# A change to a kernel

A Trainium2 kernel in raw Bass. Each change is traced through the code before it is run; then its result is given, and at the end why.

## The inputs

From the reference program:

~~~python
kernel_name = 'mk_perceiver_d2_seqx_r8_6a43cc'
~~~

The reference program's inputs, by name, type and shape:

~~~text
x: float32 [32, 64, 128]
ctx_1024: float32 [32, 1601, 128]
mask_Bx1xSxS2_if1: int32 [32, 1, 64, 1601]
L0_xattn_Wq: float32 [128, 128]
L0_xattn_Wk: float32 [128, 128]
L0_xattn_Wv: float32 [128, 128]
L0_xattn_gru_wih: float32 [384, 128]
L0_xattn_gru_whh: float32 [384, 128]
L0_xattn_gru_bih: float32 [384]
L0_xattn_gru_bhh: float32 [384]
L0_xattn_slot_norm_w: float32 [128]
L0_xattn_input_norm_w: float32 [128]
L0_attn_q_proj: float32 [128, 32]
L0_attn_k_proj: float32 [128, 32]
L0_ffn_gate_weight: float32 [8, 128]
L0_ffn_ln_gamma: float32 [128]
L0_ffn_ln_beta: float32 [128]
L0_ffn_wi: float32 [8, 128, 512]
L0_ffn_wo: float32 [8, 512, 128]
L0_ffn_conf_w1: float32 [64, 128]
L0_ffn_conf_b1: float32 [64]
L0_ffn_conf_w2: float32 [1, 64]
L0_ffn_conf_b2: float32 [1]
L0_ffn_comp_w: float32 [1, 128]
L0_ffn_comp_b: float32 [1]
L1_xattn_Wq: float32 [128, 128]
L1_xattn_Wk: float32 [128, 128]
L1_xattn_Wv: float32 [128, 128]
L1_xattn_Wo: float32 [128, 128]
L1_xattn_bo: float32 [128]
L1_attn_Wq: float32 [128, 128]
L1_attn_Wk: float32 [128, 128]
L1_attn_Wv: float32 [128, 256]
L1_attn_Wg: float32 [128, 256]
L1_attn_Wo: float32 [256, 128]
L1_attn_g_norm_w: float32 [32]
L1_ffn_gate_w: float32 [128, 8]
L1_ffn_ew1: float32 [8, 128, 256]
L1_ffn_ew2: float32 [8, 128, 256]
L1_ffn_ew3: float32 [8, 256, 128]
L1_ffn_sw1: float32 [128, 256]
L1_ffn_sw2: float32 [128, 256]
L1_ffn_sw3: float32 [256, 128]
~~~

## The kernel

This version passes the check below. Parts that the changes do not touch are left out, as marked.

~~~python
import concourse.bass as bass
from concourse import mybir
from contextlib import ExitStack
fp32 = mybir.dt.float32
bf16 = mybir.dt.bfloat16
i32 = mybir.dt.int32
ALU = mybir.AluOpType
ACT = mybir.ActivationFunctionType
AX = mybir.AxisListType
B, S, D, M = 32, 64, 128, 1601
T = B * S // 128
NC_ = -(-M // 128)
# ... lines 13 to 15 left out
class Chain:
    def __init__(self, eng, sem, per_turn=0, turn=None):
        self.eng, self.sem, self.n, self.per_turn, self.turn = eng, sem, 0, per_turn, turn
    def __call__(self, instruction):
        self.n += 1
        instruction.then_inc(self.sem, 1)
        at = self.n if self.turn is None else self.turn * self.per_turn + self.n
        self.eng.wait_ge(self.sem, at)
# ... lines 24 to 27 left out
class Memory:
# ... lines 29 to 31 left out
    def sb(self, name, shape, dt=fp32):
        return self.ctx.enter_context(self.nc.sbuf_tensor(f"{self.tag}_{name}", shape, dt))
    def ps(self, name, shape=(128, 512), dt=fp32):
        return self.ctx.enter_context(self.nc.psum_tensor(f"{self.tag}_{name}", list(shape), dt))
    def sem(self, name):
        self.sems.append(self.nc.alloc_semaphore(f"{self.tag}_{name}"))
        return self.sems[-1]
# ... lines 39 to 41 left out
class NormSems:
    def __init__(self, m):
        self.variance, self.rstd, self.shift = m.sem("ln_variance"), m.sem("ln_rstd"), m.sem("ln_shift")
        self.normed_dve, self.normed_act, self.transposed = m.sem("ln_normed_dve"), m.sem("ln_normed_act"), m.sem("ln_transposed")
        self.xnt_dve, self.xnt_act = m.sem("ln_xnt_dve"), m.sem("ln_xnt_act")
# ... lines 47 to 96 left out
def norm_block(nc, c, tag, fetch):
    with ExitStack() as ctx:
# ... lines 99 to 101 left out
        s, own = NormSems(m), m.sem("dve_own")
# ... lines 103 to 122 left out
def setup_stage(nc, c, p, keys):
    with ExitStack() as ctx:
# ... lines 125 to 130 left out
        loaded, x_loaded, zeroed, wk_scaled, folded = (m.sem(n) for n in ("loaded", "x_loaded", "zeroed", "wk_scaled", "folded"))
        own = m.sem("dve_own")
        loads = [(wq, p["L0_xattn_Wq"]), (wk, p["L0_xattn_Wk"]), (wv, p["L0_xattn_Wv"]), (wih, p["wihT"]),
                 (c.whhT, p["whhT"]), (bih, p["bih3"]), (bhh, p["bhh3"]), (ws, p["ws_col"]), (wp, p["wp_col"])]
        with nc.Block() as block:
            @block.sync
            def _(sp):
# ... lines 138 to 141 left out
                for l in range(4):
                    sp.wait_ge(keys.zeroed, l + 1)
# ... lines 144 to 148 left out
            def _(pool):
                nc.gpsimd.memset(c.ones[:, :], 1.0)
                nc.gpsimd.memset(c.half[:, :], -0.5)
                nc.gpsimd.memset(c.ident[:, :], 0.0).then_inc(zeroed, 1)
                pool.wait_ge(zeroed, 1)
                nc.gpsimd.affine_select(out=c.ident[:, :], in_=c.ident[:, :], compare_op=ALU.not_equal, fill=1.0,
                                        base=0, pattern=[[-1, 128]], channel_multiplier=1).then_inc(zeroed, 1)
                pool.wait_ge(zeroed, 2)
            @block.vector
            def _(dve):
# ... lines 159 to 167 left out
                nc.vector.tensor_scalar(c.mq[:, :], mq_ps[:, 0:128], ws[:, 0:1], float(D) ** -0.5, ALU.mult, ALU.mult)
# ... lines 169 to 174 left out
class SlotKeys:
    def __init__(self, nc, m, ctx_dram, ctxT_dram):
        self.nc, self.ctx_dram, self.ctxT_dram = nc, ctx_dram, ctxT_dram
        self.pn = [[m.sb(f"pn{l}{b}", [128, NC_, D + 1]) for b in range(2)] for l in range(4)]
        self.pT = [[m.sb(f"ctxT{l}{b}", [128, NC_ * 128]) for b in range(2)] for l in range(4)]
        self.rows_loaded = [[m.sem(f"ctx_loaded{l}{b}") for b in range(2)] for l in range(4)]
        self.turned_loaded = [m.sem(f"ctxT_loaded{l}") for l in range(4)]
        self.zeroed = m.sem("zeroed")
    def clear(self, dve):
        for l in range(4):
            for b in range(2):
                self.nc.vector.memset(self.pT[l][b][:, M:NC_ * 128], 0.0)
                last = self.nc.vector.memset(self.pn[l][b][:, FULL, 0:D], 0.0)
            last.then_inc(self.zeroed, 1)
# ... lines 189 to 191 left out
    def load_rows(self, sp, p, l):
        for b in range(2):
            rows = self.ctx_dram[2 * p + b, :, :]
            sp.dma_start(self.pn[l][b][:, 0:FULL, 0:D], rows[0:128 * FULL, :].rearrange("(c p) d -> p c d", p=128)).then_inc(self.rows_loaded[l][b], 16)
            sp.dma_start(self.pn[l][b][0:TAIL, FULL, 0:D], rows[128 * FULL:M, :]).then_inc(self.rows_loaded[l][b], 16)
def slot_attention_stage(nc, c, keys):
    R, L, NB = 3, 4, 2
# ... lines 199 to 201 left out
    with ExitStack() as ctx:
# ... lines 203 to 206 left out
        col = [[m.sb(f"col{l}{b}", [128, 3, NC_]) for b in range(NB)] for l in range(L)]
        sq = [m.sb(f"ctx_sq{b}", [128, NC_, D]) for b in range(NB)]
# ... lines 209 to 217 left out
        squared, meansq, rstd, normed, slots_in, out_turned, added = (m.sem(n) for n in (
            "ctx_squared", "ctx_meansq", "ctx_rstd", "ctx_norms", "slots_in", "out_turned", "x_added"))
        (sl_sq, q_nat, sl_meansq, sl_rstd, q_scaled, q_turned, q_ready, scored, centred, scaled, exped, slot_sum, weight, attn,
         summed, u_inv, u_scaled, u_turned, u_ready, gates, rz, n_in, n_out, slots) = (m.sem(n) for n in (
# ... lines 222 to 224 left out
        own = m.sem("dve_own")
# ... lines 226 to 240 left out
        with nc.Block() as block:
# ... lines 242 to 250 left out
            def _(pool):
                def norms(p, l, b):
# ... lines 253 to 255 left out
                    nc.gpsimd.tensor_tensor(pn[l][b][:, :, D:D + 1], ms[l][b][:, 1, :].unsqueeze(2), ms[l][b][:, 2, :].unsqueeze(2), ALU.mult).then_inc(normed, 1)
# ... lines 257 to 265 left out
                def weigh(s, b):
                    l = s % L
                    pool.wait_ge(slot_sum, NB * s + b + 1)
                    nc.gpsimd.tensor_tensor(col[l][b][:, 2, :], col[l][b][:, 1, :], ms[l][b][:, 2, :], ALU.mult).then_inc(weight, 1)
                    pool.wait_ge(weight, NB * s + b + 1)
                    nc.gpsimd.tensor_tensor(e[l][b][:, :, :], e[l][b][:, :, :], bc(col[l][b][:, 2, :], S), ALU.mult).then_inc(attn, 1)
# ... lines 272 to 285 left out
            def _(act):
                def prepare(p, l, b):
# ... lines 288 to 290 left out
                    nc.scalar.activation(sq[b][:, :, :], pn[l][b][:, :, 0:D], ACT.Square).then_inc(squared, 1)
# ... lines 292 to 303 left out
                def scale_update(t):
                    act.wait_ge(u_inv, t + 1)
                    nc.scalar.activation(un[:, :], U[t % 2][:, 0:D], ACT.Copy, scale=sc[t % L][:, 3:4]).then_inc(u_scaled, 1)
# ... lines 307 to 316 left out
                act.wait_ge(slots_in, 1)
# ... lines 318 to 323 left out
                for s in range(STEPS + 3):
# ... lines 325 to 335 left out
                    if ahead and round_of(s + 1) == 0:
                        act.wait_ge(slots_in, pair_of(s + 1) + 1)
# ... lines 338 to 350 left out
            def _(dve):
                def prepare(p, l, b, link):
                    dve.wait_ge(squared, turn_of[p, b])
                    link(nc.vector.tensor_reduce(out=ms[l][b][:, 0, :], in_=sq[b][:, :, :], op=ALU.add, axis=AX.X))
                    nc.vector.tensor_scalar(ms[l][b][:, 1, :], ms[l][b][:, 0, :], 1.0 / D, EPS, ALU.mult, ALU.add).then_inc(meansq, 1)
                def begin(s):
                    p = pair_of(s)
                    nc.vector.tensor_copy(slots_of(s)[:, :], c.XNT[:, 128 * p:128 * p + 128]).then_inc(slots_in, 1)
                def centre(s, b, link):
# ... lines 360 to 362 left out
                    link(nc.vector.tensor_reduce(out=col[l][b][:, 0, :], in_=view, op=ALU.max, axis=AX.X))
                    nc.vector.tensor_tensor(e[l][b][:, :, :], view, bc(col[l][b][:, 0, :], S), ALU.subtract).then_inc(centred, 1)
                def total(s, b, link):
                    l = s % L
                    dve.wait_ge(exped, NB * s + b + 1)
                    link(nc.vector.tensor_reduce(out=col[l][b][:, 0, :], in_=e[l][b][:, :, :], op=ALU.add, axis=AX.X))
                    nc.vector.reciprocal(col[l][b][:, 1, :], col[l][b][:, 0, :]).then_inc(slot_sum, 1)
                def finish(t):
                    p = pair_of(t)
                    dve.wait_ge(out_turned, p + 1)
                    nc.vector.tensor_tensor(c.X[:, p, :], G[:, 0:128], c.X[:, p, :], ALU.add).then_inc(added, 1)
                def query(s):
                    dve.wait_ge(q_nat, s + 1)
                    nc.vector.tensor_scalar(sc[s % L][:, 0:1], QB[:, 128:129], 1.0 / D, EPS, ALU.mult, ALU.add).then_inc(sl_meansq, 1)
                def invert(t, link):
                    g = t % L
                    dve.wait_ge(summed, t + 1)
                    link(nc.vector.tensor_scalar(sc[g][:, 2:3], U[t % 2][:, D:D + 1], EPS, None, ALU.add))
# ... lines 381 to 423 left out
            def _(pe):
# ... lines 425 to 436 left out
                def sums(s):
# ... lines 438 to 443 left out
                    for ch in range(NC_):
                        h = 128 if ch < FULL else TAIL
                        for b in range(NB):
                            last = nc.tensor.matmul(U[s % 2][S * b:S * b + S, 0:D + 1], e[l][b][0:h, ch, :],
# ... lines 448 to 452 left out
                def gate(t):
                    pe.wait_ge(u_ready, t + 1)
                    if t > 0:
                        pe.wait_ge(n_in, t)
                        if round_of(t - 1) == R - 1:
                            pe.wait_ge(added, pair_of(t - 1) + 1)
# ... lines 459 to 484 left out
                    if 0 <= t < STEPS:
                        turn_update(t)
                    if v >= 0 and round_of(v) == R - 1:
                        turn_out(v)
                    if 1 <= s <= STEPS:
                        sums(s - 1)
                    if ahead:
                        flip_query(s + 1)
                    if 0 <= t < STEPS:
                        gate(t)
def linear_attention_stage(nc, c, p):
    E = 32
    with ExitStack() as ctx:
        m = Memory(nc, ctx, "la")
        wq, wk = m.sb("wq", [128, E]), m.sb("wk", [128, E])
        qe, ke, kv = m.sb("q_expT", [E, T * 128]), m.sb("k_exp", [128, T, E]), m.sb("kv", [E, B, D + 1])
        z = m.sb("z", [128, 2, T])
        loaded, q_mm, q_exp, k_mm, k_exp, kv_mm, kv_out, num_mm, ones_set, done = (m.sem(n) for n in (
            "loaded", "q_projected", "q_exp", "k_projected", "k_exp", "kv_summed", "kv_copied", "numerators", "ones_set", "added"))
        own = m.sem("dve_own")
        def fetch(sp):
            sp.dma_start(wq[:, :], p["L0_attn_q_proj"]).then_inc(loaded, 16)
            sp.dma_start(wk[:, :], p["L0_attn_k_proj"]).then_inc(loaded, 16)
        norm_block(nc, c, "n1", fetch)
        bank = [m.ps(f"bank{q}") for q in range(8)]
        PER = 3
        SETS = [(t, min(PER, T - t)) for t in range(0, T, PER)]
        with nc.Block() as block:
            @block.tensor
            def _(pe):
                pe.wait_ge(loaded, 32)
                for t in range(T):
                    last = nc.tensor.matmul(bank[4][:, E * t:E * t + E], c.XNT[:, 128 * t:128 * t + 128], wk[:, :], start=True, stop=True)
                last.then_inc(k_mm, 1)
                for q in range(4):
                    nc.tensor.matmul(bank[q][0:E, :], wq[:, :], c.XNT[:, 512 * q:512 * q + 512], start=True, stop=True).then_inc(q_mm, 1)
                pe.wait_ge(k_exp, 1)
                for b in range(B):
                    q, h, o = 2 * (b // 8) + b % 2, 64 * (b % 2), 128 * (b // 2 % 4)
                    if q < 4 and b % 8 < 2:
                        pe.wait_ge(q_exp, q + 1)
                    last = nc.tensor.matmul(bank[q][0:E, o:o + 128], ke[h:h + 64, b // 2, :],
                                            c.XN[h:h + 64, b // 2, :], start=True, stop=True)
                    if b % 8 >= 6:
                        last.then_inc(kv_mm, 1)
                for n, (t0, k) in enumerate(SETS):
                    pe.wait_ge(kv_out, 9)
                    for t in range(t0, t0 + k):
                        for b in (2 * t, 2 * t + 1):
                            h, o = 64 * (b % 2), (D + 1) * (t - t0)
                            last = nc.tensor.matmul(bank[n][h:h + 64, o:o + D + 1], qe[:, 64 * b:64 * b + 64], kv[:, b, :], start=True, stop=True)
                    last.then_inc(num_mm, 1)
            @block.scalar
            def _(act):
                act.wait_ge(k_mm, 1)
                nc.scalar.activation(ke[:, :, :], bank[4][:, 0:T * E].rearrange("p (t e) -> p t e", e=E), ACT.Exp).then_inc(k_exp, 1)
                for q in range(4):
                    act.wait_ge(q_mm, q + 1)
                    nc.scalar.activation(qe[:, 512 * q:512 * q + 512], bank[q][0:E, :], ACT.Exp).then_inc(q_exp, 1)
            @block.vector
            def _(dve):
                link = Chain(dve, own)
                nc.vector.memset(kv[:, :, D:D + 1], 1.0).then_inc(kv_out, 1)
                for q in range(8):
                    dve.wait_ge(kv_mm, q + 1)
                    b0 = 8 * (q // 2) + q % 2
                    nc.vector.tensor_copy(kv[:, b0:b0 + 7:2, 0:D], bank[q][0:E, :].rearrange("p (b d) -> p b d", d=D)).then_inc(kv_out, 1)
                for n, (t0, k) in enumerate(SETS):
                    dve.wait_ge(num_mm, n + 1)
                    sums = bank[n][:, 0:k * (D + 1)].rearrange("p (t d) -> p t d", d=D + 1)[:, :, D]
                    link(nc.vector.tensor_scalar(z[:, 0, t0:t0 + k], sums, 1e-8, None, ALU.add))
                    link(nc.vector.reciprocal(z[:, 1, t0:t0 + k], z[:, 0, t0:t0 + k]))
                    for t in range(t0, t0 + k):
                        o = (D + 1) * (t - t0)
                        last = nc.vector.scalar_tensor_tensor(out=c.X[:, t, :], in0=bank[n][:, o:o + D], scalar=z[:, 1, t:t + 1],
                                                              in1=c.X[:, t, :], op0=ALU.mult, op1=ALU.add)
                last.then_inc(done, 1)
def capacity_moe_stage(nc, c, p):
    X8, I, CAP = 8, 512, 256
    J, SL = I // 128, CAP // 128
# ... lines 565 to 571 stand in the diff
        tokT = m.sb("tokT", [128, T * 128])
# ... lines 573 to 611 stand in the diff
                nc.gpsimd.iota(rev[:, :], pattern=[[-1, X8]], base=X8, channel_multiplier=0, allow_small_or_imprecise_dtypes=True)
                nc.gpsimd.iota(offs[:, :], pattern=[[CAP, X8]], base=0, channel_multiplier=0, allow_small_or_imprecise_dtypes=True).then_inc(const, 1)
# ... lines 614 to 631 stand in the diff
                dve.wait_ge(zeroed, 32)
                norm_dve(nc, dve, link, c.XN, TK, norm, s)
                dve.wait_ge(loaded, 32)
                for q in range(4):
                    dve.wait_ge(s.transposed, q + 1)
                    nc.vector.tensor_scalar(tokT[:, 512 * q:512 * q + 512], bank[q][:, :], ln[:, 0:1], ln[:, 1:2], ALU.mult, ALU.add).then_inc(s.xnt_dve, 1)
                dve.wait_ge(logit, 1)
                dve.wait_ge(const, 2)
                link(nc.vector.tensor_copy(lg[:, :, :], bank[4][:, 0:T * X8].rearrange("p (t e) -> p t e", e=X8)))
                link(nc.vector.tensor_reduce(out=col[:, 0, :], in_=lg[:, :, :], op=ALU.max, axis=AX.X))
                link(nc.vector.tensor_tensor(w1[:, :, :], lg[:, :, :], bc(col[:, 0, :], X8), ALU.subtract))
                nc.vector.tensor_scalar(w2[:, :, :], w1[:, :, :], 0.0, None, ALU.is_equal).then_inc(chose, 1)
                dve.wait_ge(chose, 1)
                rev_all = rev[:, :].unsqueeze(1).to_broadcast([128, T, X8])
                link(nc.vector.tensor_tensor(w2[:, :, :], w2[:, :, :], rev_all, ALU.mult))
                link(nc.vector.tensor_reduce(out=col[:, 1, :], in_=w2[:, :, :], op=ALU.max, axis=AX.X))
                nc.vector.tensor_tensor(oh[:, :, :], w2[:, :, :], bc(col[:, 1, :], X8), ALU.is_equal).then_inc(chose, 1)
                dve.wait_ge(expd, 1)
                link(nc.vector.tensor_reduce(out=col[:, 2, :], in_=w1[:, :, :], op=ALU.add, axis=AX.X))
                link(nc.vector.reciprocal(col[:, 3, :], col[:, 2, :]))
                dve.wait_ge(ranked, 1)
                src, dst = w1, w2
                link(nc.vector.memset(src[:, 0:1, :], 0.0))
                link(nc.vector.tensor_copy(src[:, 1:T, :], bank[5][:, 128:128 + (T - 1) * X8].rearrange("p (t e) -> p t e", e=X8)))
                k = 1
                while k < T:
                    nc.vector.tensor_copy(dst[:, 0:k, :], src[:, 0:k, :])
                    link(nc.vector.tensor_tensor(dst[:, k:T, :], src[:, k:T, :], src[:, 0:T - k, :], ALU.add))
                    src, dst, k = dst, src, 2 * k
                link(nc.vector.tensor_tensor(dst[:, :, :], bank[5][:, 0:128].rearrange("p (t e) -> p t e", e=X8), src[:, :, :], ALU.add))
                link(nc.vector.tensor_tensor(dst[:, :, :], dst[:, :, :], oh[:, :, :], ALU.mult))
                link(nc.vector.tensor_reduce(out=col[:, 4, :], in_=dst[:, :, :], op=ALU.add, axis=AX.X))
                link(nc.vector.tensor_scalar(col[:, 5, :], col[:, 4, :], float(CAP), None, ALU.is_lt))
                link(nc.vector.tensor_tensor(col[:, 3, :], col[:, 3, :], col[:, 5, :], ALU.mult))
                link(nc.vector.tensor_tensor(src[:, :, :], oh[:, :, :], offs[:, :].unsqueeze(1).to_broadcast([128, T, X8]), ALU.mult))
                link(nc.vector.tensor_reduce(out=col[:, 6, :], in_=src[:, :, :], op=ALU.add, axis=AX.X))
# ... lines 668 to 686 stand in the diff
            @block.scalar
            def _(act):
                act.wait_ge(zeroed, 32)
                norm_act(nc, act, c.XN, TK, norm, s)
                act.wait_ge(chose, 1)
                nc.scalar.activation(w1[:, :, :], w1[:, :, :], ACT.Exp).then_inc(expd, 1)
                for e in range(X8):
                    for j in range(J):
                        n = J * e + j
                        act.wait_ge(up, n + 1)
                        if e >= 2 and j == 0:
                            act.wait_ge(down, e - 1)
                        nc.scalar.activation(H[e % 2][:, j, :], bank[n % 4][:, 0:CAP], ACT.Gelu).then_inc(act_out, 1)
            @block.tensor
            def _(pe):
                transpose_pe(nc, pe, TK, bank, c.ident, s)
                pe.wait_ge(s.xnt_dve, 4)
                for t in range(T):
                    last = nc.tensor.matmul(bank[4][:, X8 * t:X8 * t + X8], tokT[:, 128 * t:128 * t + 128], gw[:, :], start=True, stop=True)
                last.then_inc(logit, 1)
                pe.wait_ge(chose, 2)
                oh2 = oh[:, :, :].rearrange("p t e -> p (t e)")
                nc.tensor.matmul(bank[5][:, 0:128], before[:, :], oh2, start=True, stop=True)
                nc.tensor.matmul(bank[5][:, 128:256], c.ones[:, :], oh2, start=True, stop=True).then_inc(ranked, 1)
                pe.wait_ge(back, 16)
                for q in range(4):
                    for j in range(4):
                        last = nc.tensor.transpose(bank[q][:, 128 * j:128 * j + 128], DS[:, 4 * q + j, :], c.ident[:, :])
                    last.then_inc(turned, 1)
                pe.wait_ge(w_loaded, 32)
                pe.wait_ge(dt_out, 4)
                for e in range(X8):
                    for j in range(J):
                        n = J * e + j
                        if n >= 4:
                            pe.wait_ge(act_out, n - 3)
                        nc.tensor.matmul(bank[n % 4][:, 0:CAP], wi[:, e, 128 * j:128 * j + 128], DT[:, CAP * e:CAP * e + CAP],
                                         start=True, stop=True).then_inc(up, 1)
                    pe.wait_ge(act_out, J * e + J)
                    if e >= 2:
                        pe.wait_ge(eo, e - 1)
                    for k in range(SL):
                        for j in range(J):
                            last = nc.tensor.matmul(bank[6 + e % 2][:, D * k:D * k + D], H[e % 2][:, j, 128 * k:128 * k + 128], wo[:, e, j, :],
                                                    start=(j == 0), stop=(j == J - 1))
                    last.then_inc(down, 1)
def masked_attention_stage(nc, c, p):
    H, DH, MASKED = 16, 8, -1e30
    NP, F = H // 2, 2 * DH
    PARTS_Q, PARTS_K = (0, 0, 1, 1, 0, 2), (0, 1, 0, 1, 2, 0)
    ROWS = F * len(PARTS_Q)
    PIECES = [(512 * w, min(512, M - 512 * w)) for w in range(4)]
    K_AT, V_AT = (0, 3, 6, 9), (7, 9, 11, 13)
    TURN_ROWS, FIRST = 3, 6
    WEIGH_AT = {FIRST + 5: (0, 1, 2, 3), FIRST + 9: (4, 5, 6, 7), FIRST + 14: (8, 9, 10, 11, 12)}
    SUMS_AT = FIRST + 14 - 16 + 1
    OUT1, OUT2 = 8, 12
    NE = 8
    STACKED = 16 * len(PARTS_K)
    with ExitStack() as ctx:
        m = Memory(nc, ctx, "ma")
        wq, wk, wv, wo, bo = (m.sb(n, [128, 128]) for n in ("wq", "wk", "wv", "wo", "bo"))
        QT = OT = c.XN[:, :, :].rearrange("p t d -> p (t d)")
        cT = [m.sb(f"ctxT{k}", [128, M]) for k in range(2)]
        KP, KR = m.sb("k_parts", [128, 3, M], bf16), m.sb("k_rest", [128, M])
        KF = [m.sb(f"k_stack{k}", [128, NP * M], bf16) for k in range(2)]
        KS = [flat[:, :].rearrange("p (n m) -> p n m", n=NP) for flat in KF]
        QR = m.sb("q_stack", [ROWS, NP, B * S], bf16)
        Q = [m.sb(f"q_blocks{k}", [128, NP, 2 * S], bf16) for k in range(2)]
        V = [m.sb(f"v{k}", [128, NC_, NP, F + 1]) for k in range(2)]
        mraw = m.sb("mask_raw", [128, M], i32)
        mb = [m.sb(f"mask_bias{k}", [128, M], bf16) for k in range(2)]
        masked = [m.sb(f"masked_scores{k}", [128, 512], bf16) for k in range(2)]
        ET = [m.sb(f"eT{k}", [128, 512]) for k in range(NE)]
        mx = m.sb("mx", [128, 4, 4])
        mw = m.sb("max_terms", [128, 4, 4])
        mp = mw[:, :, :].rearrange("p j t -> p (j t)").bitcast(bf16).rearrange("p (j t h) -> p j t h", j=4, h=2)[:, :, 1:4, 1]
        Osb, On, rden, acc = m.sb("sums_sb", [128, 256]), m.sb("out_norm", [128, 128]), m.sb("rden", [128, NP]), m.sb("acc", [128, S])
        blk2, blkq, eye2 = m.sb("blk2", [128, 2]), m.sb("blkq", [128, 2]), m.sb("eye2", [128, S])
        identb, eyes = m.sb("identb", [128, 128], bf16), m.sb("eyes", [128, 8, S], bf16)
        Qparts = KF[1][:, 0:3 * B * S].rearrange("p (t q) -> p t q", t=3)
        (w_loaded, const, q_mm, q_out, q_rest, q_split, q_stacked, mask_ready, q_ready, scored, maxed, max_ready, rows_mm, rows_ready,
         scored2, exped, weighed, o_read, o_turned, o_normed, o_back, o_done, projected, kh_out, k_out, split, v_out,
         out_mm, added, mask_loaded, bank_zero) = (m.sem(n) for n in (
            "w_loaded", "const", "q_projected", "q_scaled", "q_rest", "q_split", "q_stacked", "mask_ready", "q_ready", "scored", "maxed",
            "max_ready", "max_rows_mm", "max_rows", "scoredT", "exped", "weighed", "o_read", "o_turned", "o_normed",
            "o_back", "o_done", "projected", "kh_out", "k_out", "k_split", "v_out", "out_projected", "added", "mask_loaded", "bank_zero"))
        pool_own, ones_set = m.sem("pool_own"), m.sem("ones_set")
        ctx_loaded = [m.sem(f"ctx_loaded{k}") for k in range(2)]
        stacked = [m.sem(f"k_stacked{a}") for a in range(2)]
        own = m.sem("dve_own")
        UNITS = 2 * B
        def chunks_at(u, r):
            for back in (1, 2):
                ch = r + 16 * (back - 1) - FIRST
                if 0 <= u - back < UNITS and 0 <= ch < NC_:
                    yield u - back, ch
        def weighed_at(u, r):
            for back in (1, 2):
                if 0 <= u - back < UNITS:
                    for ch in WEIGH_AT.get(r + 16 * (back - 1), ()):
                        yield u - back, ch
# ... lines 789 to 791 left out
        def load_ctx(sp, b, k):
            sp.dma_start(cT[k][:, :], p["ctxT"][bass.ds(b, 1), :, :].rearrange("a d m -> (a d) m")).then_inc(ctx_loaded[k], 16)
        def load_mask(sp, b):
            rows = p["mask"][bass.ds(b, 1), :, :].rearrange("a s m -> (a s) m")
            for h in range(2):
                sp.dma_start(mraw[64 * h:64 * h + 64, :], rows).then_inc(mask_loaded, 16)
# ... lines 798 to 807 left out
        OB, PB, MB = m.ps("sums"), m.ps("proj"), m.ps("misc")
        with nc.Block() as block:
# ... lines 810 to 818 left out
            def _(pool):
# ... lines 820 to 822 left out
                nc.gpsimd.memset(eye2[:, :], 0.0).then_inc(const, 1)
# ... lines 824 to 826 left out
                for dst, k, step, base in fills:
                    pool.wait_ge(const, n)
                    nc.gpsimd.affine_select(out=dst[:, :], in_=dst[:, :], compare_op=ALU.not_equal, fill=1.0, base=-base,
                                            pattern=[[-step, k]], channel_multiplier=1).then_inc(const, 1)
                    n += 1
                half_rows = DH * len(PARTS_K)
                pool.wait_ge(const, n)
                nc.gpsimd.affine_select(out=blkq[:, :], in_=blkq[:, :], compare_op=ALU.is_gt, fill=0.0, base=1,
                                        pattern=[[-half_rows, 2]], channel_multiplier=1).then_inc(const, 1)
                pool.wait_ge(const, n + 1)
                nc.gpsimd.affine_select(out=blkq[:, :], in_=blkq[:, :], compare_op=ALU.is_gt, fill=0.0, base=half_rows,
                                        pattern=[[half_rows, 2]], channel_multiplier=-1).then_inc(const, 1)
                pool.wait_ge(const, n + 2)
                nc.gpsimd.tensor_copy(eyes[0:S, :, :], eye2[0:S, :].unsqueeze(1).to_broadcast([S, 8, S])).then_inc(const, 1)
                nc.gpsimd.tensor_copy(identb[:, :], c.ident[:, :]).then_inc(const, 1)
# ... lines 842 to 847 left out
            def _(act):
                for q in range(4):
                    act.wait_ge(q_mm, q + 1)
                    nc.scalar.activation(QT[:, 512 * q:512 * q + 512], (S1 + S2)[q][:, :], ACT.Copy, scale=float(DH) ** -0.5).then_inc(q_out, 1)
# ... lines 852 to 866 left out
        with nc.Block() as block:
# ... lines 868 to 891 left out
            def _(pool):
# ... lines 893 to 897 left out
                def prepare(b, k):
# ... lines 899 to 902 left out
                    q = QR[:, :, bass.ds(64 * b, S)].unsqueeze(2).to_broadcast([ROWS, NP, 2, S])
# ... lines 904 to 995 left out
            def _(dve):
# ... lines 997 to 1000 left out
                def slot(u, link):
# ... lines 1002 to 1004 left out
                    for r in range(16):
# ... lines 1006 to 1013 left out
                        if a == 1 and b >= 1 and r == OUT1:
                            dve.wait_ge(o_turned, b)
                            turned = MB[:, 0:256].rearrange("p (n f) -> p n f", f=32)
                            link(nc.vector.reciprocal(rden[:, :], turned[:, :, F]))
                            nc.vector.tensor_tensor(On[:, :].rearrange("p (n f) -> p n f", f=F), turned[:, :, 0:F], bc(rden[:, :], F), ALU.mult).then_inc(o_normed, 1)
# ... lines 1019 to 1023 left out
                    if u < UNITS:
                        dve.wait_ge(maxed, 16 * u + 16)
                        nc.vector.tensor_reduce(out=mw[:, :, 0], in_=mx[:, :, :], op=ALU.max, axis=AX.X)
                        link(nc.vector.tensor_reduce(out=mp[:, :, 0], in_=mx[:, :, :], op=ALU.max, axis=AX.X, negate=True))
                        with nc.allow_low_precision(reason="the three parts of the maximum are bf16, their sums fp32"):
                            link(nc.vector.tensor_reduce(out=mp[:, :, 1], in_=mw[:, :, 0:2], op=ALU.add, axis=AX.X, negate=True))
                            nc.vector.tensor_reduce(out=mp[:, :, 2], in_=mw[:, :, 0:3], op=ALU.add, axis=AX.X, negate=True).then_inc(max_ready, 1)
# ... lines 1031 to 1036 left out
            def _(act):
# ... lines 1038 to 1051 left out
                def rows(v):
# ... lines 1053 to 1065 left out
                def slot(u):
                    b, a = u // 2, u % 2
                    for r in range(16):
# ... lines 1069 to 1072 left out
                        if 1 <= u <= UNITS and r == TURN_ROWS:
                            rows(u - 1)
# ... lines 1075 to 1084 left out
        with nc.Block() as block:
# ... lines 1086 to 1092 left out
            def _(dve):
                nc.vector.tensor_tensor(c.X[:, :, :], c.X[:, :, :], bo[:, :].unsqueeze(1).to_broadcast([128, T, D]), ALU.add).then_inc(added, 1)
                dve.wait_ge(added, 1)
                for q in range(4):
                    dve.wait_ge(out_mm, q + 1)
                    nc.vector.tensor_tensor(c.X[:, 4 * q:4 * q + 4, :], (S1 + S2)[q][:, :].rearrange("p (t d) -> p t d", d=D), c.X[:, 4 * q:4 * q + 4, :], ALU.add).then_inc(added, 1)
def retention_stage(nc, c, p):
    NH, DQ, DV = 8, 16, 32
    HH, NG = 2, 4
    with ExitStack() as ctx:
# ... lines 1103 to 1113 left out
        (loaded, qk_mm, roped, blocked, vg_mm, v_out, g_act, g_out, s_mm, p_out, o_mm, o_sq, o_ms, o_rs, o_done, t_mm, t_act, y_mm, added, own, half_set) = (
            m.sem(n) for n in ("loaded", "qk_projected", "roped", "q_blocked", "vg_projected", "v_out", "gate_tanh", "gate_out", "scored", "decayed",
                               "o_summed", "o_squared", "o_meansq", "o_rstd", "o_done", "turned", "turned_out", "y_projected", "added", "dve_own", "half_set"))
# ... lines 1117 to 1199 left out
        with nc.Block() as block:
# ... lines 1201 to 1224 left out
            def _(dve):
# ... lines 1226 to 1228 left out
                for n in range(4):
                    part = slice(4 * NH * n, 4 * NH * n + 4 * NH)
                    dve.wait_ge(o_sq, 2 * n + 2)
                    link(nc.vector.tensor_reduce(out=ms[:, 0, part], in_=sq[:, 1024 * n:1024 * n + 1024].rearrange("p (h d) -> p h d", d=DV), op=ALU.add, axis=AX.X))
# ... lines 1233 to 1240 left out
        with nc.Block() as block:
# ... lines 1242 to 1263 left out
            def _(dve):
                for q in range(4):
                    dve.wait_ge(y_mm, q + 1)
                    xs = c.X[:, 4 * q:4 * q + 4, :]
                    nc.vector.tensor_tensor(xs, bank[4 + q][:, :].rearrange("p (t d) -> p t d", d=D), xs, ALU.add).then_inc(added, 1)
def top2_moe_stage(nc, c, p):
    X8, H = 8, 256
    J, Q = H // 128, 4
    N = X8 + 1
    with ExitStack() as ctx:
        m = Memory(nc, ctx, "tm")
        w1, w2, w3 = m.sb("w1", [128, N, H]), m.sb("w2", [128, N, H]), m.sb("w3", [128, N, J, D])
        gw = m.sb("gate", [128, X8])
        lg, a1, a2, o1, o2 = (m.sb(n, [128, T, X8]) for n in ("logits", "work1", "work2", "first", "second"))
        col, wt = m.sb("col", [128, 8, T]), m.sb("weights", [128, T, N])
        rev = m.sb("rev", [128, X8])
        SIL = [m.sb(f"silu{k}", [128, 512]) for k in range(3)]
        G = [m.sb(f"hidden{k}", [128, J, 512]) for k in range(3)]
        g_loaded, w_loaded, rev_set, logit, expd, shifted, weighed, up, silu, gated, down, added, own = (m.sem(n) for n in (
            "g_loaded", "w_loaded", "rev_set", "logits", "exp", "shifted", "weighed", "up", "silu", "gated", "down", "added", "dve_own"))
        def fetch(sp):
            sp.dma_start(gw[:, :], p["gate1"]).then_inc(g_loaded, 16)
            for e in range(N):
                src = [p[n][e] for n in ("ew1", "ew2", "ew3")] if e < X8 else [p[n] for n in ("sw1", "sw2", "sw3")]
# ... lines 1288 to 1292 left out
        with nc.Block() as block:
            @block.gpsimd
            def _(pool):
                nc.gpsimd.iota(rev[:, :], pattern=[[-1, X8]], base=X8, channel_multiplier=0, allow_small_or_imprecise_dtypes=True).then_inc(rev_set, 1)
            @block.tensor
            def _(pe):
                pe.wait_ge(g_loaded, 16)
                for t in range(T):
                    last = nc.tensor.matmul(bank[6][:, X8 * t:X8 * t + X8], c.XNT[:, 128 * t:128 * t + 128], gw[:, :], start=True, stop=True)
                last.then_inc(logit, 1)
                def rise(e, q):
                    for j in range(J):
# ... lines 1305 to 1309 left out
                        last.then_inc(up, 1)
                def fall(e, q):
                    n = e * Q + q
                    pe.wait_ge(gated, J * n + J)
                    if n >= 2:
                        pe.wait_ge(added, n - 1)
# ... lines 1316 to 1321 left out
                    last.then_inc(down, 1)
# ... lines 1323 to 1332 left out
            def _(act):
                act.wait_ge(shifted, 1)
                nc.scalar.activation(col[:, 3, :], col[:, 2, :], ACT.Exp).then_inc(expd, 1)
                for n in range(N * Q * J):
                    act.wait_ge(up, n + 1)
# ... lines 1338 to 1341 left out
            def _(dve):
                link = Chain(dve, own)
                rev_all = rev[:, :].unsqueeze(1).to_broadcast([128, T, X8])
                dve.wait_ge(logit, 1)
                link(nc.vector.tensor_copy(lg[:, :, :], bank[6][:, 0:T * X8].rearrange("p (t e) -> p t e", e=X8)))
                dve.wait_ge(rev_set, 1)
                def best(src, top, onehot):
                    link(nc.vector.tensor_reduce(out=col[:, top, :], in_=src, op=ALU.max, axis=AX.X))
                    link(nc.vector.tensor_tensor(a1[:, :, :], src, bc(col[:, top, :], X8), ALU.is_equal))
                    link(nc.vector.tensor_tensor(a1[:, :, :], a1[:, :, :], rev_all, ALU.mult))
                    link(nc.vector.tensor_reduce(out=col[:, 7, :], in_=a1[:, :, :], op=ALU.max, axis=AX.X))
                    link(nc.vector.tensor_tensor(onehot, a1[:, :, :], bc(col[:, 7, :], X8), ALU.is_equal))
# ... lines 1354 to 1357 left out
                nc.vector.tensor_tensor(col[:, 2, :], col[:, 1, :], col[:, 0, :], ALU.subtract).then_inc(shifted, 1)
                dve.wait_ge(expd, 1)
                link(nc.vector.tensor_scalar(col[:, 4, :], col[:, 3, :], 1.0, None, ALU.add))
                link(nc.vector.reciprocal(col[:, 5, :], col[:, 4, :]))
                link(nc.vector.tensor_tensor(col[:, 6, :], col[:, 5, :], col[:, 3, :], ALU.mult))
                nc.vector.tensor_tensor(o1[:, :, :], o1[:, :, :], bc(col[:, 5, :], X8), ALU.mult)
                link(nc.vector.tensor_tensor(o2[:, :, :], o2[:, :, :], bc(col[:, 6, :], X8), ALU.mult))
                nc.vector.tensor_tensor(wt[:, :, 0:X8], o1[:, :, :], o2[:, :, :], ALU.add)
                nc.vector.memset(wt[:, :, X8:N], 1.0).then_inc(weighed, 1)
# ... lines 1367 to 1372 left out
                def collect(e, q):
                    n = e * Q + q
                    dve.wait_ge(down, n + 1)
# ... lines 1376 to 1378 left out
                    last.then_inc(added, 1)
                    if n >= 1:
                        dve.wait_ge(added, n)
# ... lines 1382 to 1390 left out
def store_stage(nc, c, out):
    with ExitStack() as ctx:
        m = Memory(nc, ctx, "st")
        stored = m.sem("stored")
        with nc.Block() as block:
            @block.sync
            def _(sp):
                sp.dma_start(out.rearrange("b s d -> (b s) d").rearrange("(t p) d -> p t d", p=128), c.X[:, :, :]).then_inc(stored, 16)
                sp.wait_ge(stored, 16)
def perceiver(nc, p, out):
    with ExitStack() as ctx:
        m = Memory(nc, ctx, "c")
        c = Common()
        c.X, c.XN, c.XNT = m.sb("X", [128, T, D]), m.sb("XN", [128, T, D]), m.sb("XNT", [128, T * 128])
# ... lines 1405 to 1417 left out
def rotary_tables(np):
# ... lines 1419 to 1427 left out
    head = (row[:, None] // DQ % 2 == np.arange(2)[None, :]) * float(DQ) ** -0.5
# ... lines 1429 to 1431 left out
def by_feature(w):
    return w.T.reshape(D, 2, 4, D // 8).transpose(0, 1, 3, 2).reshape(D, D)
def kernel(**inputs):
# ... lines 1435 to 1460 left out
    for name, v in laid.items():
        v = np.ascontiguousarray(v)
        arrays["in_" + name] = v
        p[name] = nc.dram_tensor("in_" + name, v.shape, mybir.dt.from_np(v.dtype), kind="ExternalInput").ap()
    out = nc.dram_tensor("out", (B, S, D), fp32, kind="ExternalOutput").ap()
# ... lines 1466 to 1468 left out
~~~

## The check

Each version is built for the chip and then run in the instruction-level simulator with its race detector on. The run must end, and the outputs must be finite and agree with the reference within bounds. A version can fail by a data race, a semaphore race, a deadlock, NaN or inf, wrong values, a read of memory that it has not written, or a refusal by the build. The simulator fills memory that was never written with NaN and refuses most reads of bytes that still belong to an earlier tile.

## Change 1, to the kernel above

~~~diff
--- before.py
+++ after.py
@@ -565,7 +565,8 @@
     TRASH = X8 * CAP
     with ExitStack() as ctx:
         m = Memory(nc, ctx, "cm")
-        TK, DS, DT = m.sb("tokens", [128, T, D]), m.sb("dispatched", [128, T, D]), m.sb("dispatchedT", [128, T * 128])
+        TKI, DSI, DT = m.sb("tokens", [128, T, D + 1]), m.sb("dispatched", [128, T, D + 1]), m.sb("dispatchedT", [128, T * 128])
+        TK, DS = TKI[:, :, 0:D], DSI[:, :, 0:D]
         wi, wo = m.sb("wi", [128, X8, I]), m.sb("wo", [128, X8, J, D])
         H = [m.sb(f"hidden{k}", [128, J, CAP]) for k in range(2)]
         gw, ln = m.sb("gateT", [128, X8]), m.sb("ln", [128, 2])
@@ -573,39 +574,37 @@
         before, rev, offs = m.sb("before", [128, 128]), m.sb("rev", [128, X8]), m.sb("offs", [128, X8])
         lg, w1, w2, oh = (m.sb(n, [128, T, X8]) for n in ("logits", "work1", "work2", "onehot"))
         col = m.sb("col", [128, 8, T])
-        idx, gidx = m.sb("idx", [128, T], i32), m.sb("gather_idx", [128, T], i32)
-        zrow, trash = m.sb("zrow", [128, D]), m.sb("trash_row", [128, T])
+        idx, home = m.sb("idx", [128, T], i32), m.sb("home_idx", [128, T], i32)
+        trash = m.sb("trash_row", [128, T])
         norm = NormTiles(m)
-        slots_dram = nc.dram_tensor("slots_in", (TRASH + 128 * T, D), fp32, kind="Internal").ap()
-        eout_dram = nc.dram_tensor("slots_out", (TRASH + 128, D), fp32, kind="Internal").ap()
+        slots_dram = nc.dram_tensor("slots_in", (TRASH + 128 * T, D + 1), fp32, kind="Internal").ap()
+        home_dram = nc.dram_tensor("tokens_out", (128 * T + TRASH, D), fp32, kind="Internal").ap()
         s, own = NormSems(m), m.sem("dve_own")
         loaded, w_loaded, const, zero, zeroed, logit, expd, chose, ranked, routed = (m.sem(n) for n in (
             "loaded", "w_loaded", "const", "zero", "zeroed", "logits", "exp", "chosen", "ranks", "routed"))
-        sent, back, turned, dt_out, up, act_out, down, eo, eo_out, got, added, trashed, dve_up = (m.sem(n) for n in (
-            "sent", "back", "turned", "dispT", "up", "hidden", "down", "expert_rows", "stored", "gathered", "added", "trashed", "dve_up"))
+        sent, back, turned, dt_out, up, act_out, down, eo, returned, homed, added = (m.sem(n) for n in (
+            "sent", "back", "turned", "dispT", "up", "hidden", "down", "expert_rows", "returned", "homed", "added"))
+        got = [m.sem(f"got{n}") for n in range(4)]
         def fetch(sp):
             sp.dma_start(gw[:, :], p["gateT0"]).then_inc(loaded, 16)
             sp.dma_start(ln[:, :], p["ln_cols"]).then_inc(loaded, 16)
             sp.wait_ge(zero, 2)
-            sp.dma_start(slots_dram[0:TRASH, :].rearrange("(t p) d -> p t d", p=128), TK[:, :, :]).then_inc(zeroed, 16)
-            sp.dma_start(eout_dram[TRASH:TRASH + 128, :], zrow[:, :]).then_inc(zeroed, 16)
+            sp.dma_start(slots_dram[0:TRASH, :].rearrange("(t p) d -> p t d", p=128), TKI[:, :, :]).then_inc(zeroed, 16)
+            sp.dma_start(home_dram[0:128 * T, :].rearrange("(t p) d -> p t d", p=128), TK[:, :, :]).then_inc(zeroed, 16)
             sp.dma_start(wi[:, :, :], p["wi"].rearrange("e h i -> h e i")).then_inc(w_loaded, 16)
             sp.dma_start(wo[:, :, :, :], p["wo"].rearrange("e (j i) h -> i e j h", i=128)).then_inc(w_loaded, 16)
         nc.gpsimd.memset(TK[:, :, :], 0.0).then_inc(zero, 1)
-        nc.gpsimd.memset(zrow[:, :], 0.0).then_inc(zero, 1)
+        nc.gpsimd.iota(TKI[:, :, D], pattern=[[128, T]], base=128 * T, channel_multiplier=1, allow_small_or_imprecise_dtypes=True).then_inc(zero, 1)
         norm_block(nc, c, "n2", fetch)
         bank = [m.ps(f"bank{q}") for q in range(8)]
         with nc.Block() as block:
             @block.sync
             def _(sp):
                 sp.wait_ge(sent, 16 * T)
-                sp.dma_start(DS[:, :, :], slots_dram[0:TRASH, :].rearrange("(t p) d -> p t d", p=128)).then_inc(back, 16)
-                for e in range(X8):
-                    sp.wait_ge(eo, e + 1)
-                    rows = eout_dram[CAP * e:CAP * e + CAP, :].rearrange("(t p) d -> p t d", p=128)
-                    sp.dma_start(rows, DS[:, SL * e:SL * e + SL, :]).then_inc(eo_out, 16)
-                sp.wait_ge(eo_out, 16 * X8)
-                sp.wait_ge(zeroed, 32)
+                sp.dma_start(DSI[:, :, :], slots_dram[0:TRASH, :].rearrange("(t p) d -> p t d", p=128)).then_inc(back, 16)
+                sp.wait_ge(returned, 16 * T)
+                for n in range(4):
+                    sp.dma_start(TK[:, 4 * n:4 * n + 4, :], home_dram[512 * n:512 * n + 512, :].rearrange("(t p) d -> p t d", p=128)).then_inc(got[n], 16)
             @block.gpsimd
             def _(pool):
                 nc.gpsimd.iota(trash[:, :], pattern=[[128, T]], base=TRASH, channel_multiplier=1, allow_small_or_imprecise_dtypes=True)
@@ -614,18 +613,22 @@
                 nc.gpsimd.affine_select(out=before[:, :], in_=c.ones[:, :], compare_op=ALU.is_gt, fill=0.0,
                                         base=0, pattern=[[1, 128]], channel_multiplier=-1).then_inc(const, 1)
                 norm_pool(nc, pool, c.half, norm, s)
+                pool.wait_ge(zeroed, 32)
+                nc.gpsimd.iota(TKI[:, :, D], pattern=[[128, T]], base=0, channel_multiplier=1, allow_small_or_imprecise_dtypes=True).then_inc(const, 1)
+                pool.wait_ge(const, 3)
                 pool.wait_ge(routed, 1)
-                pool.wait_ge(zeroed, 32)
                 pool.wait_ge(s.normed_act, 4)
                 for t in range(T):
                     nc.gpsimd.indirect_dma_start(out=slots_dram, out_offset=bass.IndirectOffsetOnAxis(ap=idx[:, t:t + 1], axis=0),
-                                                 in_=TK[:, t, :], in_offset=None).then_inc(sent, 16)
-                pool.wait_ge(eo_out, 16 * X8)
+                                                 in_=TKI[:, t, :], in_offset=None).then_inc(sent, 16)
                 pool.wait_ge(sent, 16 * T)
-                for t in range(T):
-                    nc.gpsimd.indirect_dma_start(out=TK[:, t, :], out_offset=None, in_=eout_dram,
-                                                 in_offset=bass.IndirectOffsetOnAxis(ap=gidx[:, t:t + 1], axis=0)).then_inc(got, 16)
-                pool.wait_ge(got, 16 * T)
+                pool.wait_ge(homed, 1)
+                for e in range(X8):
+                    pool.wait_ge(eo, e + 1)
+                    for k in range(SL * e, SL * e + SL):
+                        nc.gpsimd.indirect_dma_start(out=home_dram, out_offset=bass.IndirectOffsetOnAxis(ap=home[:, k:k + 1], axis=0),
+                                                     in_=DS[:, k, :], in_offset=None).then_inc(returned, 16)
+                pool.wait_ge(returned, 16 * T)
             @block.vector
             def _(dve):
                 link = Chain(dve, own)
@@ -668,19 +671,18 @@
                 link(nc.vector.tensor_tensor(col[:, 6, :], col[:, 6, :], col[:, 4, :], ALU.add))
                 link(nc.vector.tensor_tensor(col[:, 0, :], col[:, 6, :], trash[:, :], ALU.subtract))
                 link(nc.vector.tensor_tensor(col[:, 0, :], col[:, 0, :], col[:, 5, :], ALU.mult))
-                nc.vector.tensor_tensor(idx[:, :], col[:, 0, :], trash[:, :], ALU.add)
-                link(nc.vector.tensor_scalar(col[:, 1, :], col[:, 6, :], -float(TRASH), None, ALU.add))
-                link(nc.vector.tensor_tensor(col[:, 1, :], col[:, 1, :], col[:, 5, :], ALU.mult))
-                nc.vector.tensor_scalar(gidx[:, :], col[:, 1, :], float(TRASH), None, ALU.add).then_inc(routed, 1)
+                nc.vector.tensor_tensor(idx[:, :], col[:, 0, :], trash[:, :], ALU.add).then_inc(routed, 1)
                 link(nc.vector.tensor_tensor(c.X[:, :, :], c.X[:, :, :], c.XN[:, :, :], ALU.add))
                 for q in range(4):
                     dve.wait_ge(turned, q + 1)
                     nc.vector.tensor_scalar(DT[:, 512 * q:512 * q + 512], bank[q][:, :], ln[:, 0:1], ln[:, 1:2], ALU.mult, ALU.add).then_inc(dt_out, 1)
+                nc.vector.tensor_copy(home[:, :], DSI[:, :, D]).then_inc(homed, 1)
                 for e in range(X8):
                     dve.wait_ge(down, e + 1)
                     nc.vector.tensor_copy(DS[:, SL * e:SL * e + SL, :], bank[6 + e % 2][:, 0:SL * D].rearrange("p (t d) -> p t d", d=D)).then_inc(eo, 1)
-                dve.wait_ge(got, 16 * T)
                 for t in range(T):
+                    if t % 4 == 0:
+                        dve.wait_ge(got[t // 4], 16)
                     last = nc.vector.scalar_tensor_tensor(out=c.X[:, t, :], in0=TK[:, t, :], scalar=col[:, 3, t:t + 1], in1=c.X[:, t, :],
                                                           op0=ALU.mult, op1=ALU.add)
                 last.then_inc(added, 1)
~~~

### Trace

1. The diff, hunk by hunk.
 - Tiles: `TKI`, `DSI` are [128, T, D + 1]; `TK`, `DS` become views of columns 0:D. `gidx` becomes `home`; `zrow` goes.
 - DRAM: `slots_dram` rows widen to 129; `eout_dram` gives way to `home_dram` (2048 + 2048 rows of 128).
 - Semaphores: `eo_out`, `trashed`, `dve_up`, single `got` out; `returned`, `homed`, four `got[n]` in.
 - `fetch`: both zeroing DMAs change source or target. The `zrow` memset becomes an iota on column D.
 - sync: the eight expert stores become four loads of `home_dram` into `TK`.
 - gpsimd: a second iota on column D, sends 129 wide, the gather replaced by 16 scatters to `home_dram`.
 - vector: the `gidx` arithmetic goes, a copy to `home` arrives, one `got` wait becomes four.

2. Sizes. T = 32·64/128 = 16, TRASH = 8·256 = 2048. Each of the two tiles grows by 16·4 = 64 bytes per partition, and `zrow` returned 512, so SBUF use falls. Semaphores: 13 names become 11 plus 4, two more; `masked_attention_stage` names more than thirty in one stage, so this count is no new peak.

3. Initial contents of column D. The first iota gives 2048 + 128t + p, in `TKI[:, :, D]`; the memset covers columns 0:D. The bytes are disjoint, so no wait between them is needed. `sp.wait_ge(zero, 2)` needs both increments. The DMA to `slots_dram[0:TRASH]` puts row 128t + p at value 2048 + 128t + p: slot s carries 2048 + s. Slot 0 holds 2048, slot 1000 holds 3048, slot 2047 holds 4095. All fit below the 4096 rows of `home_dram`. The second DMA sends zeros from `TK` to `home_dram[0:2048]`. Neither leaves an unwritten byte in its source.

4. Can the second iota overwrite column D while the zeroing DMA reads it? `pool.wait_ge(zeroed, 32)` stands directly before it, and only those two DMAs increment `zeroed`, 16 each; 32 means both landed. Value becomes 128t + p. Then `pool.wait_ge(const, 3)`: the printed increments are one by the `offs` iota, one by `affine_select`, one here, all from Pool. DVE's `wait_ge(const, 2)` still means the first two, since the third is issued later, after the norm work and a DMA wait, on the same engine. PE reads `before` after `chose` 2, which DVE reaches past `const` 2. Closed.

5. Column D against the norm writers. ACT and DVE may be writing `TK` while Pool writes column D. Rows of 129 floats: token t occupies elements 129t to 129t + 127, the index 129t + 128. No shared byte. The bodies of `norm_dve`, `norm_act` and `transpose_pe` are left out; the calls hand them the same three-dimensional shape with unit inner step.

6. Sends. For t = 0, 7, 15, `TKI[:, t, :]` is 129 wide, as are the destination rows. Writers: ACT through `s.normed_act` 4, DVE through `routed` (after its norm and the `s.transposed` waits), Pool through `const` 3. `idx` now carries `.then_inc(routed, 1)` itself; its input `col[:, 0, :]` is closed by the preceding `link`. A kept token lands at its slot below 2048; a dropped one at its own trash row from 2048 to 4095. The Trainium skill's DMA page demands unique indices within one DMA; slot ranks are distinct and trash rows are per token, so they are.

7. Does `home` hold the right numbers? SP loads `DSI` after `sent` reaches 256. PE waits `back` 16, transposes, raises `turned`; DVE waits `turned` 4 before the copy, so the load precedes the copy through PE. A used slot gives the token's row 0..2047, an unused one 2048 + s. fp32 to i32 is exact here. Within any scatter k, 128 slots hold distinct rows, and the sets across k are disjoint as well. No row is written twice.

8. Expert output. DVE overwrites `DS` after `down` e + 1; `turned` 4 ended PE's reads, and column D is outside the view. Pool waits `homed` 1 and `eo` e + 1, then scatters k = 2e, 2e + 1: e = 0 gives 0, 1; e = 4 gives 8, 9; e = 7 gives 14, 15. SL = 2, `DS` writes match. Zeroing of `home_dram` finished before (`zeroed` 32). The removed `eo_out` waits guarded the store to DRAM; that store is gone.

9. Return. `sp.wait_ge(returned, 16 * T)` is 256 = 16 scatters × 16, the full count, which the skill's DMA page requires before data is trusted. SP then writes `TK[:, 4n:4n+4, :]`. Earlier readers of `TK`: PE's transposes, ended before `routed`; sends, ended by SP's own `sent` wait; zeroing DMAs, ended earlier. Each load has a private `got[n]`, and DVE waits 16 at t = 0, 4, 8, 12 before reading those four rows. Partial counts cannot mix.

10. Could the order cycle? SP waits `returned`, from Pool; Pool waits `homed` and `eo`, from DVE; DVE waits `turned` and `down`, from PE; PE waits `back`, `dt_out`, `act_out`, `eo`. PE's `eo` wait is e − 1, satisfied by earlier copies. DVE reaches `got` only after all eight `eo`. SP issues `back` before its `returned` wait. No loop.

11. Values. A dropped token reads its zero row and `col[:, 3, :]` was multiplied by the zero flag, so it contributes 0. Unused slots contain zeros, pass through finite experts, and end in rows never reloaded. `home_dram` 0..2047 is all initialised; `slots_dram` trash rows are never read.

12. Weighing: no fault follows from the printed lines. The riskiest new access is the scatter through `home`, whose indices travel through column D; `const` 3, `back`/`turned` and `homed` close it. A smaller doubt is Pool's strided column written beside `TK` rows, disjoint by byte. The forecast is that the version passes.

Verdict before the run: it passes the check (chance of passing: 85 in 100).

### Result

The version passed the check. It also gave the right result on a Trainium2 chip.

## Why change 1 passed

A near version failed with a data race:

~~~text
RaceCondition: Single-core race (core 0)
WRITE(tokens_out) without proper synchronization with prior op WRITE(tokens_out) that updates cm_returned to 16, but this WRITE only waited on cm_returned >= 0 since its last clear or decrement (96 increments before that are not counted). Both are SDMA packets (numbered per (queue, engine) ring, over the whole run, in the order their producers registered them): prior is packet #16 on SWDGE queue 0 (qPoolDynamic) engine 4; current is packet #17 on SWDGE queue 0 (qPoolDynamic) engine 4: same ring (engine 4), but no packet from #16 up to (not including) #17 carries DMB or WB, and a bit on the lat [cut]
[cut]
~~~

From that version to this one:

~~~diff
--- before.py
+++ after.py
@@ -579,5 +579,5 @@
         norm = NormTiles(m)
         slots_dram = nc.dram_tensor("slots_in", (TRASH + 128 * T, D + 1), fp32, kind="Internal").ap()
-        home_dram = nc.dram_tensor("tokens_out", (128 * T + 128, D), fp32, kind="Internal").ap()
+        home_dram = nc.dram_tensor("tokens_out", (128 * T + TRASH, D), fp32, kind="Internal").ap()
         s, own = NormSems(m), m.sem("dve_own")
         loaded, w_loaded, const, zero, zeroed, logit, expd, chose, ranked, routed = (m.sem(n) for n in (
@@ -595,5 +595,5 @@
             sp.dma_start(wo[:, :, :, :], p["wo"].rearrange("e (j i) h -> i e j h", i=128)).then_inc(w_loaded, 16)
         nc.gpsimd.memset(TK[:, :, :], 0.0).then_inc(zero, 1)
-        nc.gpsimd.iota(TKI[:, :, D], pattern=[[0, T]], base=128 * T, channel_multiplier=1, allow_small_or_imprecise_dtypes=True).then_inc(zero, 1)
+        nc.gpsimd.iota(TKI[:, :, D], pattern=[[128, T]], base=128 * T, channel_multiplier=1, allow_small_or_imprecise_dtypes=True).then_inc(zero, 1)
         norm_block(nc, c, "n2", fetch)
         bank = [m.ps(f"bank{q}") for q in range(8)]
~~~

The easiest place to break is the sixteen scatters into `home_dram`. Pool waits on `eo` once per expert and on `returned` only after the loop, so nothing orders one scatter after another. The skill's DMA page says that two DMAs through the same engine are not ordered, and the message says the same for two packets of one ring without DMB or WB. The scatters must therefore write different rows.

The iota `pattern=[[128, T]], base=128 * T` does this: an unused slot s carries 2048 + s, one of 2048 rows of its own, and a used slot carries its token's row from 0 to 2047. `(128 * T + TRASH, D)` holds all 4096.

The near version had `pattern=[[0, T]]` and 128 spare rows. Every unused slot on partition p then carried 2048 + p, whatever its column. Two scatters with an unused slot on the same partition write the same row, which fits the message: WRITE against WRITE on `tokens_out`, with the later one having waited only on `cm_returned >= 0`. The prior write brings `cm_returned` to 16, so it is likely the scatter of k = 0; the message does not name the second, likely k = 1.

The trace in hindsight. The forecast was right. Step 7 decided it: unused slots give 2048 + s, the sets across k are disjoint, and "No row is written twice". The near version's race is what that step rules out. Step 5 rested on the left-out norm bodies, and step 6's distinct slot ranks were asserted rather than worked through. The pass settles both doubts for the simulator, and the right result on the chip supports them there. Step 12 named the right access, but the waits it lists order the indices before the scatters; what keeps the scatters apart from each other is the disjoint rows of step 7.

To carry over. When several indirect scatters into one DRAM tensor are in flight with no wait between them, check that the row indices are distinct across all of them, including the spare rows given to unused entries.
